# PSUM bank layout for the transpose, key and query staging, with the semaphore waits around key spreading

A Trainium2 kernel in raw Bass, reviewed for correctness before it was run.

## The reference

~~~python
import numpy as np
import jax
import jax.numpy as jnp
def _softmax(x, axis=-1):
    return jax.nn.softmax(x, axis=axis)
def _gelu(x):
    return jax.nn.gelu(x, approximate=True)
def _silu(x):
    return jax.nn.silu(x)
def _sigmoid(x):
    return jax.nn.sigmoid(x)
def _layernorm(x, axis=-1, eps=1e-05):
    m = jnp.mean(x, axis=axis, keepdims=True)
    v = jnp.var(x, axis=axis, keepdims=True)
    return (x - m) / jnp.sqrt(v + eps)
def _scatter_add(tgt, idx, src, axis=0):
    return tgt.at[idx].add(src)
def _segment_sum(src, seg, n):
    return jax.ops.segment_sum(src, seg, n)
kernel_name = 'mk_adj_seq_d1_adj_r2_60f6d4'
def setup_inputs(seed: int=0):
    np.random.seed(seed)
    _w = jnp.asarray
    def _rec_inputs():
        import jax
        import jax.numpy as jnp
        _gk = jax.random.key(seed)
        x = -0.0005207 + 1.001 * jax.random.normal(jax.random.fold_in(_gk, 1), (64, 128, 256), jnp.float32)
        _w = (1.0 + jnp.arange(128, dtype=jnp.float32)) ** (-0.5)
        _w = _w / _w.mean()
        _pij = jnp.clip(0.03125 * _w[:, None] * _w[None, :], 0.0, 1.0)
        _a = jax.random.uniform(jax.random.fold_in(_gk, 2), (64, 128, 128)) < _pij
        adj = _a
        return (x, adj)
    x, adj = _rec_inputs()
    def _L0_gnn_setup():
        import jax, jax.numpy as jnp
        import numpy as np
        HIDDEN = 256
        HEADS = 8
        HEAD_DIM = HIDDEN // HEADS
        D_FF = 4 * HIDDEN
        NEG = -1000000000.0
        def _layernorm(x, g, b, eps=1e-05):
            mu = jnp.mean(x, axis=-1, keepdims=True)
            var = jnp.var(x, axis=-1, keepdims=True)
            return (x - mu) * jax.lax.rsqrt(var + eps) * g + b
        key = jax.random.key(seed)
        ks = jax.random.split(key, 16)
        B, S = (2, 1024)
        s = 1.0 / np.sqrt(HIDDEN)
        inp = {'x': jax.random.normal(ks[0], (B, S, HIDDEN), dtype=jnp.float32), 'adj_mask': jax.random.bernoulli(ks[1], 0.5, (B, S, S)), 'ln1_g': jnp.ones((HIDDEN,), jnp.float32), 'ln1_b': jnp.zeros((HIDDEN,), jnp.float32), 'ln2_g': jnp.ones((HIDDEN,), jnp.float32), 'ln2_b': jnp.zeros((HIDDEN,), jnp.float32), 'Wq': jax.random.uniform(ks[2], (HIDDEN, HIDDEN), jnp.float32, -s, s), 'bq': jnp.zeros((HIDDEN,), jnp.float32), 'Wk': jax.random.uniform(ks[3], (HIDDEN, HIDDEN), jnp.float32, -s, s), 'bk': jnp.zeros((HIDDEN,), jnp.float32), 'Wv': jax.random.uniform(ks[4], (HIDDEN, HIDDEN), jnp.float32, -s, s), 'bv': jnp.zeros((HIDDEN,), jnp.float32), 'Wo': jax.random.uniform(ks[5], (HIDDEN, HIDDEN), jnp.float32, -s, s), 'bo': jnp.zeros((HIDDEN,), jnp.float32), 'W1': jax.random.uniform(ks[6], (HIDDEN, D_FF), jnp.float32, -s, s), 'b1': jnp.zeros((D_FF,), jnp.float32), 'W2': jax.random.uniform(ks[7], (D_FF, HIDDEN), jnp.float32, -1.0 / np.sqrt(D_FF), 1.0 / np.sqrt(D_FF)), 'b2': jnp.zeros((HIDDEN,), jnp.float32)}
        return inp
    _L0_gnn_all = _L0_gnn_setup()
    _L0_gnn_in = {k: v for k, v in _L0_gnn_all.items() if k in ('ln1_g', 'ln1_b', 'ln2_g', 'ln2_b', 'Wq', 'bq', 'Wk', 'bk', 'Wv', 'bv', 'Wo', 'bo', 'W1', 'b1', 'W2', 'b2')}
    del _L0_gnn_all
    return {'x': x, 'adj': adj, 'L0_gnn_ln1_g': _L0_gnn_in['ln1_g'], 'L0_gnn_ln1_b': _L0_gnn_in['ln1_b'], 'L0_gnn_ln2_g': _L0_gnn_in['ln2_g'], 'L0_gnn_ln2_b': _L0_gnn_in['ln2_b'], 'L0_gnn_Wq': _L0_gnn_in['Wq'], 'L0_gnn_bq': _L0_gnn_in['bq'], 'L0_gnn_Wk': _L0_gnn_in['Wk'], 'L0_gnn_bk': _L0_gnn_in['bk'], 'L0_gnn_Wv': _L0_gnn_in['Wv'], 'L0_gnn_bv': _L0_gnn_in['bv'], 'L0_gnn_Wo': _L0_gnn_in['Wo'], 'L0_gnn_bo': _L0_gnn_in['bo'], 'L0_gnn_W1': _L0_gnn_in['W1'], 'L0_gnn_b1': _L0_gnn_in['b1'], 'L0_gnn_W2': _L0_gnn_in['W2'], 'L0_gnn_b2': _L0_gnn_in['b2']}
def reference(x, adj, L0_gnn_ln1_g, L0_gnn_ln1_b, L0_gnn_ln2_g, L0_gnn_ln2_b, L0_gnn_Wq, L0_gnn_bq, L0_gnn_Wk, L0_gnn_bk, L0_gnn_Wv, L0_gnn_bv, L0_gnn_Wo, L0_gnn_bo, L0_gnn_W1, L0_gnn_b1, L0_gnn_W2, L0_gnn_b2):
    import jax
    import jax.numpy as jnp
    def _L0_gnn_ref(x, adj_mask, ln1_g, ln1_b, ln2_g, ln2_b, Wq, bq, Wk, bk, Wv, bv, Wo, bo, W1, b1, W2, b2):
        import jax, jax.numpy as jnp
        import numpy as np
        HIDDEN = 256
        HEADS = 8
        HEAD_DIM = HIDDEN // HEADS
        D_FF = 4 * HIDDEN
        NEG = -1000000000.0
        def _layernorm(x, g, b, eps=1e-05):
            mu = jnp.mean(x, axis=-1, keepdims=True)
            var = jnp.var(x, axis=-1, keepdims=True)
            return (x - mu) * jax.lax.rsqrt(var + eps) * g + b
        B, S, H = x.shape
        nx = _layernorm(x, ln1_g, ln1_b)
        q = (nx @ Wq + bq).reshape(B, S, HEADS, HEAD_DIM)
        k = (nx @ Wk + bk).reshape(B, S, HEADS, HEAD_DIM)
        v = (nx @ Wv + bv).reshape(B, S, HEADS, HEAD_DIM)
        scores = jnp.einsum('bqhd,bkhd->bhqk', q, k) / np.sqrt(HEAD_DIM)
        scores = jnp.where(adj_mask[:, None, :, :], scores, NEG)
        attn = jax.nn.softmax(scores, axis=-1)
        out = jnp.einsum('bhqk,bkhd->bqhd', attn, v).reshape(B, S, H)
        out = out @ Wo + bo
        x = x + out
        nx = _layernorm(x, ln2_g, ln2_b)
        mlp = jax.nn.gelu(nx @ W1 + b1, approximate=False) @ W2 + b2
        return x + mlp
    x = _L0_gnn_ref(x, adj, L0_gnn_ln1_g, L0_gnn_ln1_b, L0_gnn_ln2_g, L0_gnn_ln2_b, L0_gnn_Wq, L0_gnn_bq, L0_gnn_Wk, L0_gnn_bk, L0_gnn_Wv, L0_gnn_bv, L0_gnn_Wo, L0_gnn_bo, L0_gnn_W1, L0_gnn_b1, L0_gnn_W2, L0_gnn_b2)
    return x
_drawn_inputs = setup_inputs
def setup_inputs(seed=0):
    import zlib
    import numpy as np
    out = dict(_drawn_inputs(seed))
    spreads = {'L0_gnn_ln1_g': (1.0, 0.2),
     'L0_gnn_ln1_b': (0.0, 0.1),
     'L0_gnn_ln2_g': (1.0, 0.2),
     'L0_gnn_ln2_b': (0.0, 0.387),
     'L0_gnn_bq': (0.0, 0.8),
     'L0_gnn_bk': (0.0, 0.8),
     'L0_gnn_bv': (0.0, 0.1),
     'L0_gnn_bo': (0.0, 0.1),
     'L0_gnn_b1': (0.0, 0.1),
     'L0_gnn_b2': (0.0, 0.1)}
    factors = {}
    for name, (base, spread) in spreads.items():
        noise = np.random.default_rng([zlib.crc32(name.encode()), seed]).standard_normal(out[name].shape)
        drawn = base * np.exp(spread * noise) if base else spread * noise
        out[name] = jnp.asarray(drawn.astype(out[name].dtype))
    for name, factor in factors.items():
        out[name] = (out[name] * factor).astype(out[name].dtype)
    return out
~~~

## The kernel before

This version failed with a data race:

~~~text
PsumBankConflict: PSUM bank conflict (core 0): DVE READ(bank1) and the earlier Activation READ(bank1) both use PSUM bank 1, partitions 0-31, and nothing orders them: the earlier instruction is Activation instruction #20 and engine DVE is only synchronized with Activation instructions through #19. Two engines may not access one 2048-byte PSUM bank within the same 32-partition quadrant at the same time, reads included and whether or not their bytes overlap (here partitions 0-127 on Activation and 0-127 on DVE): the bank is one single-ported RAM per partition and the hardware does not arbitrate. On trn2 the NEFF runs to completion and NRT reports TRAINIUM_NC_ERROR_TYPE_PSUM_COLLISION (NRT_EXEC_COMPLETED_WITH_ERR, code 1004), a colliding read can return corrupted data and a colliding Activation or DVE write is mostly dropped; measured for every pairing of a PE write, an Activation read or write and a DVE read or write in one block, clean across quadrants and across banks. Order the two with a semaphore wait, or put them on different banks. (neuron-cc's scheduler fences such pairs, in a pass concourse does not run; Tile serializes the accesses to each PSUM bank.)
Prior Instruction I-357 : ACT Activation out=[dt.float32r@k_halves_set+256:[[1024, 128], [1, 256]]] in=[dt.float32@bank1_set+256:[[512, 128], [1, 256]], dt.float32@qkv_bias_set+3:[[6, 128], [1, 1]], 1, 0] func=ActivationFunctionType.Identity  update:S[k_hi_done]++1
[cut]
~~~

~~~python
import concourse.bass as bass
from concourse import mybir
from contextlib import ExitStack
FP32 = mybir.dt.float32
F32R = mybir.dt.float32r
U8 = mybir.dt.uint8
ALU = mybir.AluOpType
ACT = mybir.ActivationFunctionType
P = 128
EPS = 1e-5
MASKED = 1e30
def build_gnn_layer(nc, x, adj, ln1_g, ln1_b, ln2_g, ln2_b, wq, bq, wk, bk, wv, bv, wo, bo,
                    w1, b1, w2, b2, out):
    G, S, H = x.shape
    HEADS = 8
    D = H // HEADS
    FF = w1.shape[1]
    KT = H // P
    HPT = P // D
    FT = FF // P
    PAIRS = G // 2
    T2 = 2 * S
    BG = 4
    TB = BG * S
    BLOCKS = G // BG
    SCALE = float(D) ** -0.5
    assert S == P and H == 2 * P and HPT == 4 and FT == 8
    ctx = ExitStack()
    with ctx:
        def sb(name, shape, dt=FP32):
            return ctx.enter_context(nc.sbuf_tensor(name, shape, dt))
        def sem(name):
            return ctx.enter_context(nc.semaphore(name))
        xs = sb("xs", [P, G, H])
        adj_u8 = sb("adj_u8", [P, G, S], U8)
        first_f32 = sb("first_f32", [P, 3 * KT * H])
        qkv_raw = first_f32[:, :].rearrange("p (n k c) -> p n k c", n=3, k=KT)
        wqkv_hi = sb("wqkv_hi", [P, 3, KT, H], F32R)
        wqkv_lo = sb("wqkv_lo", [P, 3, KT, H], F32R)
        wo_sb = sb("wo_sb", [P, KT, H])
        wo_hi = sb("wo_hi", [P, KT, H], F32R)
        wo_lo = sb("wo_lo", [P, KT, H], F32R)
        w1_hi = sb("w1_hi", [P, KT, FF], F32R)
        w1_lo = sb("w1_lo", [P, KT, FF], F32R)
        w2_hi = sb("w2_hi", [P, FT, H], F32R)
        w2_lo = sb("w2_lo", [P, FT, H], F32R)
        GW = FF * KT // H
        LATE = (G - 2 * GW) // 2
        w1_raw = xs[:, G - 2 * GW:G - GW, :].rearrange("p (k g) c -> p k (g c)", k=KT)
        w2_raw = xs[:, G - GW:G, :]
        ln_cols = sb("ln_cols", [P, 4, KT])
        bias_cols = sb("bias_cols", [P, 3, KT])
        b1_cols = sb("b1_cols", [P, FT])
        qkv_bias = sb("qkv_bias", [P, 3, KT])
        mlp_bias = sb("mlp_bias", [P, FT])
        bv_wide = sb("bv_wide", [P, KT, P])
        bo_rows = sb("bo_rows", [P, H])
        b2_rows = sb("b2_rows", [P, H])
        out_bias = sb("out_bias", [P, H])
        ident = sb("ident", [P, P])
        minus_half = sb("minus_half", [P, BG])
        stats = sb("stats", [P, 2, 6])
        mv = sb("mv", [P, 2, 2])
        var_eps = sb("var_eps", [P, 2])
        rstd = sb("rstd", [P, 2])
        nx = sb("nx", [P, 2, H])
        nt_hi = sb("nt_hi", [P, KT, T2], F32R)
        nt_lo = sb("nt_lo", [P, KT, T2], F32R)
        q_hi = sb("q_hi", [P, KT, T2], F32R)
        q_lo = sb("q_lo", [P, KT, T2], F32R)
        k_halves = sb("k_halves", [P, 2, KT, T2], F32R)
        kz_all = sb("kz_all", [P, 2 * KT * HPT * T2], F32R)
        kz = kz_all[:, :].rearrange("p (u k j t) -> p u k j t", u=2, k=KT, j=HPT)
        v_sb = sb("v_sb", [P, 2, H])
        mask_add = sb("mask_add", [P, 2, S])
        z_all = sb("z_all", [P, HEADS * S])
        z_neg = z_all[:, :].rearrange("p (h k) -> p h k", h=HEADS)
        min_z = sb("min_z", [P, HEADS])
        e_sb = sb("e_sb", [P, HEADS, S])
        sums = sb("sums", [P, HEADS])
        rinv = sb("rinv", [P, HEADS])
        p_sb = sb("p_sb", [P, HEADS, S])
        pT = sb("pT", [P, HEADS, S])
        oT_hi = sb("oT_hi", [P, KT, S], F32R)
        oT_lo = sb("oT_lo", [P, KT, S], F32R)
        stats2 = sb("stats2", [P, BG, 6])
        mv2 = sb("mv2", [P, BG, 2])
        var_eps2 = sb("var_eps2", [P, BG])
        rstd2 = sb("rstd2", [P, BG])
        nx2 = first_f32[:, 0:BG * H].rearrange("p (g c) -> p g c", g=BG)
        h_sb = z_all[:, :].rearrange("p (u t) -> p u t", u=2)
        n2_even = sb("n2_even", [P, 2, KT, TB], F32R)
        part = 2 * KT * TB
        n2_odd = kz_all[:, 0:part].rearrange("p (u k t) -> p u k t", u=2, k=KT)
        h_hi = kz_all[:, part:part + 2 * TB].rearrange("p (u t) -> p u t", u=2)
        h_lo = kz_all[:, part + 2 * TB:part + 4 * TB].rearrange("p (u t) -> p u t", u=2)
        n2_hi = [n2_even[:, 0, :, :], n2_odd[:, 0, :, :]]
        n2_lo = [n2_even[:, 1, :, :], n2_odd[:, 1, :, :]]
        bank = [ctx.enter_context(nc.psum_tensor(f"bank{n}", [P, 512], FP32)) for n in range(8)]
        q_ps = bank[0][:, :].rearrange("p (k t) -> p k t", k=KT)
        tk_ps = bank[1][:, :].rearrange("p (k t) -> p k t", k=KT)
        v_ps = bank[2][:, :].rearrange("p (g c) -> p g c", g=2)
        s_ps = [bank[3 + k][:, :].rearrange("p (h k) -> p h k", h=HPT) for k in range(KT)]
        pt_ps = [bank[5 + k][:, :].rearrange("p (h q) -> p h q", h=HPT) for k in range(KT)]
        o_ps = bank[7][:, 0:H].rearrange("p (k q) -> p k q", k=KT)
        wo_ps = bank[7][:, H:2 * H]
        t2_ps = [bank[k] for k in range(KT)]
        h_ps = [bank[2], bank[3]]
        y_ps = [bank[4 + j][:, 0:H] for j in range(BG)]
        wait_taken = sem("wait_taken")
        x_in = sem("x_in")
        adj_in = sem("adj_in")
        qkv_in = sem("qkv_in")
        small_in = sem("small_in")
        rows_in = sem("rows_in")
        wo_in = sem("wo_in")
        mlp_in = sem("mlp_in")
        out_done = sem("out_done")
        id_zero = sem("id_zero")
        consts = sem("consts")
        kz_zero = sem("kz_zero")
        w_hi = sem("w_hi")
        w_lo = sem("w_lo")
        mlp_hi = sem("mlp_hi")
        mlp_lo = sem("mlp_lo")
        bias_mm = sem("bias_mm")
        bias_done = sem("bias_done")
        bv_done = sem("bv_done")
        bo_mm = sem("bo_mm")
        bo_done = sem("bo_done")
        stats_done = sem("stats_done")
        mv_done = sem("mv_done")
        var_done = sem("var_done")
        rstd_done = sem("rstd_done")
        nx_done = sem("nx_done")
        mask_done = sem("mask_done")
        xb_done = sem("xb_done")
        t_done = sem("t_done")
        hi_done = sem("hi_done")
        lo_done = sem("lo_done")
        k_mm = sem("k_mm")
        q0_mm = sem("q0_mm")
        q_mm = sem("q_mm")
        v_mm = sem("v_mm")
        k_hi_done = sem("k_hi_done")
        k_lo_done = sem("k_lo_done")
        kz_in = sem("kz_in")
        q_hi_done = sem("q_hi_done")
        q_lo_done = sem("q_lo_done")
        wo_hi_done = sem("wo_hi_done")
        wo_lo_done = sem("wo_lo_done")
        v_out = sem("v_out")
        s_mm = sem("s_mm")
        z_done = sem("z_done")
        e_done = sem("e_done")
        rinv_done = sem("rinv_done")
        p_done = sem("p_done")
        pt_mm = sem("pt_mm")
        pt_first = sem("pt_first")
        pt_even = sem("pt_even")
        pt_odd = sem("pt_odd")
        pv_mm = sem("pv_mm")
        o_hi_done = sem("o_hi_done")
        o_lo_done = sem("o_lo_done")
        wo_mm = sem("wo_mm")
        x1_done = sem("x1_done")
        stats2_done = sem("stats2_done")
        mv2_done = sem("mv2_done")
        var2_done = sem("var2_done")
        rstd2_done = sem("rstd2_done")
        nx2_done = sem("nx2_done")
        xb2_done = sem("xb2_done")
        t2_mm = sem("t2_mm")
        n2_hi_done = sem("n2_hi_done")
        n2_lo_done = sem("n2_lo_done")
        w1_mm = sem("w1_mm")
        gelu_done = sem("gelu_done")
        h_hi_done = sem("h_hi_done")
        h_lo_done = sem("h_lo_done")
        w2_mm = sem("w2_mm")
        y_out = sem("y_out")
        def wait(eng, s, value):
            if not isinstance(value, int) or value > 0:
                eng.wait_ge(s, value)
        def apart(dve):
            dve.sem_inc(wait_taken, 1)
        block = ctx.enter_context(nc.Block())
        @block.sync
        def _(sp):
            x_pairs = x.rearrange("g p c -> p g c")
            out_blocks = out.rearrange("g p c -> p g c")
            def load_pair(i):
                wait(sp, x_in, 16 * i)
                sp.dma_start(xs[:, bass.ts(i, 2), :], x_pairs[:, bass.ts(i, 2), :]).then_inc(x_in, 16)
            def spread_keys(i):
                wait(sp, k_hi_done, KT * i + KT)
                wait(sp, k_lo_done, KT * i + KT)
                wait(sp, s_mm, 4 * i)
                wait(sp, kz_in, 16 * HPT * i)
                for j in range(HPT):
                    q = slice(D * j, D * j + D)
                    sp.dma_start(kz[q, :, :, j, :].rearrange("p u k t -> p (u k) t").bitcast(FP32),
                                 k_halves[q, :, :, :].rearrange("p u k t -> p (u k) t").bitcast(FP32)).then_inc(kz_in, 16)
            load_pair(0)
            sp.dma_start(adj_u8[:, :, :], adj).then_inc(adj_in, 16)
            load_pair(1)
            sp.dma_start(wo_sb[:, :, :], wo.rearrange("(k p) n -> p k n", p=P)).then_inc(wo_in, 16)
            sp.dma_start(w1_raw, w1.rearrange("(k p) n -> p k n", p=P)).then_inc(mlp_in, 16)
            sp.dma_start(w2_raw, w2.rearrange("(f p) n -> p f n", p=P)).then_inc(mlp_in, 16)
            load_pair(2)
            sp.wait_ge(kz_zero, 1)
            spread_keys(0)
            with nc.sync.Fori(3, LATE) as i:
                load_pair(i)
                spread_keys(i - 2)
            sp.wait_ge(mlp_lo, KT + 1)
            sp.wait_ge(bias_mm, 2)
            with nc.sync.Fori(LATE, PAIRS) as i:
                load_pair(i)
                spread_keys(i - 2)
            spread_keys(PAIRS - 2)
            spread_keys(PAIRS - 1)
            with nc.sync.Fori(0, BLOCKS) as t:
                sp.wait_ge(y_out, BG * t + BG)
                sp.dma_start(out_blocks[:, bass.ts(t, BG), :], xs[:, bass.ts(t, BG), :])\
                    .then_inc(out_done, 16)
            sp.wait_ge(out_done, 16 * BLOCKS)
        @block.gpsimd
        def _(pool):
            nc.gpsimd.memset(ident[:, :], 0.0).then_inc(id_zero, 1)
            pool.wait_ge(id_zero, 1)
            nc.gpsimd.affine_select(out=ident[:, :], in_=ident[:, :], compare_op=ALU.not_equal,
                                    fill=1.0, base=0, pattern=[[-1, P]], channel_multiplier=1)\
                .then_inc(consts, 1)
            nc.gpsimd.memset(minus_half[:, :], -0.5).then_inc(consts, 1)
            pool.wait_ge(consts, 2)
            for n, row in enumerate((bo, b2)):
                dst = (bo_rows, b2_rows)[n]
                nc.gpsimd.dma_start(dst[:, :], row.partition_broadcast(P)).then_inc(rows_in, 16)
            def inv_std(i):
                wait(pool, var_done, i + 1)
                wait(pool, nx_done, i)
                nc.gpsimd.tensor_tensor(rstd[:, :], var_eps[:, :], minus_half[:, 0:2], ALU.pow)\
                    .then_inc(rstd_done, 1)
            def normalise(g):
                for k in range(KT):
                    wait(pool, rinv_done, 2 * g + k + 1)
                    wait(pool, pt_mm, 2 * g)
                    hs = slice(HPT * k, HPT * k + HPT)
                    nc.gpsimd.tensor_tensor(p_sb[:, hs, :], e_sb[:, hs, :],
                                            rinv[:, hs].unsqueeze(2).to_broadcast([P, HPT, S]),
                                            ALU.mult).then_inc(p_done, 1)
            def add_out_bias(i):
                wait(pool, nx_done, i + 1)
                nc.gpsimd.tensor_tensor(xs[:, bass.ts(i, 2), :], xs[:, bass.ts(i, 2), :],
                                        out_bias[:, :].unsqueeze(1).to_broadcast([P, 2, H]),
                                        ALU.add).then_inc(xb_done, 1)
            def inv_std2(t):
                wait(pool, var2_done, t + 1)
                nc.gpsimd.tensor_tensor(rstd2[:, :], var_eps2[:, :], minus_half[:, :], ALU.pow)\
                    .then_inc(rstd2_done, 1)
            def pair(i, ahead):
                normalise(2 * i)
                if ahead >= 1:
                    add_out_bias(i + 1)
                if ahead >= 2:
                    inv_std(i + 2)
                if ahead == 0:
                    inv_std2(0)
                normalise(2 * i + 1)
            inv_std(0)
            inv_std(1)
            pool.wait_ge(bo_done, 1)
            add_out_bias(0)
            pair(0, 2)
            with nc.gpsimd.Fori(1, PAIRS - 2) as i:
                pair(i, 2)
            pair(PAIRS - 2, 1)
            pair(PAIRS - 1, 0)
            def add_mlp_bias(t):
                wait(pool, nx2_done, t + 1)
                nc.gpsimd.tensor_tensor(xs[:, bass.ts(t, BG), :], xs[:, bass.ts(t, BG), :],
                                        b2_rows[:, :].unsqueeze(1).to_broadcast([P, BG, H]),
                                        ALU.add).then_inc(xb2_done, 1)
            add_mlp_bias(0)
            with nc.gpsimd.Fori(1, BLOCKS) as t:
                inv_std2(t)
                add_mlp_bias(t)
        @block.scalar
        def _(act):
            for n, w in enumerate((wq, wk, wv)):
                act.dma_start(qkv_raw[:, n, :, :], w.rearrange("(k p) n -> p k n", p=P))\
                    .then_inc(qkv_in, 16)
            for n, v in enumerate((ln1_g, ln1_b, ln2_g, ln2_b)):
                act.dma_start(ln_cols[:, n, :], v).then_inc(small_in, 16)
            for n, v in enumerate((bq, bk, bv)):
                act.dma_start(bias_cols[:, n, :], v).then_inc(small_in, 16)
            act.dma_start(b1_cols[:, :], b1).then_inc(small_in, 16)
            act.wait_ge(qkv_in, 48)
            act.wait_ge(small_in, 128)
            for n in range(3):
                for k in range(KT):
                    nc.scalar.activation(wqkv_hi[:, n, k, :], qkv_raw[:, n, k, :], ACT.Copy,
                                         scale=ln_cols[:, 0, k:k + 1]).then_inc(w_hi, 1)
            def upper_half(i):
                wait(act, t_done, i + 1)
                wait(act, q_mm, i)
                nc.scalar.activation(nt_hi[:, :, :], tk_ps, ACT.Copy).then_inc(hi_done, 1)
            def keys_hi(i):
                wait(act, k_mm, i + 1)
                wait(act, kz_in, 16 * HPT * i)
                for k in range(KT):
                    nc.scalar.activation(k_halves[:, 0, k, :], tk_ps[:, k, :], ACT.Identity,
                                         bias=qkv_bias[:, 1, k:k + 1]).then_inc(k_hi_done, 1)
            def queries_hi(i, k):
                wait(act, q0_mm if k == 0 else q_mm, i + 1)
                wait(act, s_mm, 4 * i)
                nc.scalar.activation(q_hi[:, k, :], q_ps[:, k, :], ACT.Identity,
                                     bias=qkv_bias[:, 0, k:k + 1]).then_inc(q_hi_done, 1)
            def masks(i):
                wait(act, z_done, 2 * HEADS * i)
                nc.scalar.activation(mask_add[:, :, :], adj_u8[:, bass.ts(i, 2), :], ACT.Copy,
                                     scale=MASKED, bias=-MASKED).then_inc(mask_done, 1)
            def heads_hi(g):
                wait(act, pv_mm, g + 1)
                wait(act, wo_mm, g)
                nc.scalar.activation(oT_hi[:, :, :], o_ps, ACT.Copy).then_inc(o_hi_done, 1)
            def values(i):
                wait(act, v_mm, i + 1)
                wait(act, pv_mm, 2 * i)
                nc.scalar.activation(v_sb[:, :, :], v_ps, ACT.Copy).then_inc(v_out, 1)
            def exps(g, heads):
                for h in heads:
                    wait(act, z_done, HEADS * g + h + 1)
                    if h == 0:
                        wait(act, p_done, 2 * g)
                    nc.scalar.activation(e_sb[:, h, :], z_neg[:, h, :], ACT.Exp,
                                         bias=min_z[:, h:h + 1], scale=-1.0,
                                         accum_out=sums[:, h:h + 1]).then_inc(e_done, 1)
            def weights_out(g, k, out_sem):
                wait(act, pt_mm, 2 * g + k + 1)
                wait(act, pv_mm, g)
                nc.scalar.activation(pT[:, HPT * k:HPT * k + HPT, :], pt_ps[k], ACT.Copy).then_inc(out_sem, 1)
            def pair(i, first, last):
                if not last:
                    upper_half(i + 1)
                exps(2 * i, range(HPT))
                if not first:
                    weights_out(2 * i - 1, 0, pt_first)
                exps(2 * i, range(HPT, HEADS))
                if not first:
                    heads_hi(2 * i - 1)
                if not last:
                    keys_hi(i + 1)
                values(i)
                exps(2 * i + 1, range(HEADS))
                if not last:
                    masks(i + 1)
                weights_out(2 * i, 0, pt_first)
                weights_out(2 * i, 1, pt_even)
                if not last:
                    queries_hi(i + 1, 0)
                heads_hi(2 * i)
                if not last:
                    queries_hi(i + 1, 1)
            def upper_half2(t, par):
                for k in range(KT):
                    wait(act, t2_mm, KT * t + k + 1)
                    wait(act, w1_mm, FT * (t - 1))
                    nc.scalar.activation(n2_hi[par][:, k, :], t2_ps[k][:, :], ACT.Copy)\
                        .then_inc(n2_hi_done, 1)
            upper_half(0)
            act.wait_ge(bias_done, 1)
            keys_hi(0)
            queries_hi(0, 0)
            queries_hi(0, 1)
            act.wait_ge(adj_in, 16)
            masks(0)
            act.wait_ge(wo_in, 16)
            nc.scalar.activation(wo_hi[:, :, :], wo_sb[:, :, :], ACT.Copy).then_inc(wo_hi_done, 1)
            act.wait_ge(mlp_in, 32)
            for k in range(KT):
                nc.scalar.activation(w1_hi[:, k, :], w1_raw[:, k, :], ACT.Copy,
                                     scale=ln_cols[:, 2, k:k + 1]).then_inc(mlp_hi, 1)
            nc.scalar.activation(w2_hi[:, :, :], w2_raw, ACT.Copy).then_inc(mlp_hi, 1)
            pair(0, True, False)
            with nc.scalar.Fori(1, PAIRS - 1) as i:
                pair(i, False, False)
            pair(PAIRS - 1, False, True)
            upper_half2(0, 0)
            weights_out(G - 1, 0, pt_first)
            heads_hi(G - 1)
            def gelu(t, f):
                wait(act, w1_mm, FT * t + f + 1)
                wait(act, h_lo_done, FT * t + f - 1)
                nc.scalar.activation(h_sb[:, f % 2, :], h_ps[f % 2][:, :], ACT.Gelu,
                                     bias=mlp_bias[:, f:f + 1]).then_inc(gelu_done, 1)
            def mlp_block(t, par, last):
                for f in range(FT):
                    gelu(t, f)
                    if f == 4 and not last:
                        upper_half2(t + 1, 1 - par)
            mlp_block(0, 0, False)
            with nc.scalar.Fori(0, (BLOCKS - 2) // 2) as u:
                mlp_block(2 * u + 1, 1, False)
                mlp_block(2 * u + 2, 0, False)
            mlp_block(BLOCKS - 1, 1, True)
        @block.vector
        def _(dve):
            nc.vector.memset(kz_all[:, :].bitcast(FP32), 0.0).then_inc(kz_zero, 1)
            def pair_stats(i):
                wait(dve, x_in, 16 * i + 16)
                for j in range(2):
                    nc.vector.bn_stats(stats[:, j, :], xs[:, 2 * i + j, :]).then_inc(stats_done, 1)
                for j in range(2):
                    wait(dve, stats_done, 2 * i + j + 1)
                    apart(dve)
                    nc.vector.bn_aggr(mv[:, j, :], stats[:, j, :]).then_inc(mv_done, 1)
                wait(dve, mv_done, 2 * i + 2)
                wait(dve, rstd_done, i)
                nc.vector.tensor_scalar(var_eps[:, :], mv[:, :, 1], EPS, None, ALU.add)\
                    .then_inc(var_done, 1)
            def pair_norm(i):
                wait(dve, rstd_done, i + 1)
                wait(dve, t_done, i)
                for j in range(2):
                    last = nc.vector.tensor_scalar(nx[:, j, :], xs[:, 2 * i + j, :], mv[:, j, 0:1],
                                                   rstd[:, j:j + 1], ALU.subtract, ALU.mult)
                last.then_inc(nx_done, 1)
            def scores(g, j):
                wait(dve, e_done, HEADS * g)
                for h in range(HEADS):
                    if h % HPT == 0:
                        wait(dve, s_mm, 2 * g + h // HPT + 1)
                        apart(dve)
                    nc.vector.tensor_tensor_reduce(
                        out=z_neg[:, h, :], in0=s_ps[h // HPT][:, h % HPT, :], in1=mask_add[:, j, :],
                        scale=-SCALE, scalar=3e38, op0=ALU.add, op1=ALU.min,
                        accum_out=min_z[:, h:h + 1]).then_inc(z_done, 1)
            def reciprocals(g, k):
                wait(dve, e_done, HEADS * g + HPT * (k + 1))
                hs = slice(HPT * k, HPT * k + HPT)
                nc.vector.reciprocal(rinv[:, hs], sums[:, hs]).then_inc(rinv_done, 1)
            def weights_out(i):
                g = 2 * i + 1
                wait(dve, pt_mm, 2 * g + 2)
                wait(dve, pv_mm, g)
                nc.vector.tensor_copy(pT[:, HPT:HEADS, :], pt_ps[1]).then_inc(pt_odd, 1)
            def heads_lo(g):
                wait(dve, o_hi_done, g + 1)
                wait(dve, wo_mm, g)
                nc.vector.tensor_tensor(oT_lo[:, :, :], o_ps, oT_hi[:, :, :].bitcast(FP32),
                                        ALU.subtract).then_inc(o_lo_done, 1)
            def residual(i, g):
                wait(dve, wo_mm, g + 1)
                wait(dve, xb_done, i + 1)
                nc.vector.tensor_tensor(xs[:, g, :], wo_ps, xs[:, g, :], ALU.add).then_inc(x1_done, 1)
            def lower_half(i):
                wait(dve, hi_done, i + 1)
                wait(dve, q_mm, i)
                nc.vector.tensor_tensor(nt_lo[:, :, :], tk_ps, nt_hi[:, :, :].bitcast(FP32), ALU.subtract)\
                    .then_inc(lo_done, 1)
            def keys_lo(i):
                wait(dve, kz_in, 16 * HPT * i)
                for k in range(KT):
                    wait(dve, k_hi_done, KT * i + k + 1)
                    nc.vector.scalar_tensor_tensor(
                        out=k_halves[:, 1, k, :], in0=tk_ps[:, k, :], scalar=qkv_bias[:, 1, k:k + 1],
                        in1=k_halves[:, 0, k, :].bitcast(FP32), op0=ALU.add, op1=ALU.subtract)\
                        .then_inc(k_lo_done, 1)
            def queries_lo(i, k):
                wait(dve, q_hi_done, KT * i + k + 1)
                wait(dve, s_mm, 4 * i)
                nc.vector.scalar_tensor_tensor(
                    out=q_lo[:, k, :], in0=q_ps[:, k, :], scalar=qkv_bias[:, 0, k:k + 1],
                    in1=q_hi[:, k, :].bitcast(FP32), op0=ALU.add, op1=ALU.subtract).then_inc(q_lo_done, 1)
            dve.wait_ge(consts, 2)
            pair_stats(0)
            pair_norm(0)
            dve.wait_ge(qkv_in, 48)
            dve.wait_ge(small_in, 128)
            for n in range(3):
                for k in range(KT):
                    dve.wait_ge(w_hi, n * KT + k + 1)
                    nc.vector.scalar_tensor_tensor(
                        out=wqkv_lo[:, n, k, :], in0=qkv_raw[:, n, k, :], scalar=ln_cols[:, 0, k:k + 1],
                        in1=wqkv_hi[:, n, k, :].bitcast(FP32), op0=ALU.mult, op1=ALU.subtract).then_inc(w_lo, 1)
            dve.wait_ge(bias_mm, 1)
            bias_ps = bank[7]
            nc.vector.tensor_tensor(qkv_bias[:, :, :], bias_ps[:, 0:3 * KT].rearrange("p (n k) -> p n k", n=3),
                                    bias_cols[:, :, :], ALU.add).then_inc(bias_done, 1)
            lower_half(0)
            dve.wait_ge(bias_done, 1)
            for k in range(KT):
                last = nc.vector.tensor_scalar(bv_wide[:, k, :], ident[:, :], 0.0, qkv_bias[:, 2, k:k + 1],
                                               ALU.mult, ALU.add)
            last.then_inc(bv_done, 1)
            keys_lo(0)
            pair_stats(1)
            pair_norm(1)
            queries_lo(0, 0)
            queries_lo(0, 1)
            dve.wait_ge(wo_hi_done, 1)
            nc.vector.tensor_tensor(wo_lo[:, :, :], wo_sb[:, :, :], wo_hi[:, :, :].bitcast(FP32), ALU.subtract)\
                .then_inc(wo_lo_done, 1)
            dve.wait_ge(rows_in, 32)
            dve.wait_ge(bo_mm, 1)
            nc.vector.tensor_tensor(out_bias[:, :], wo_ps, bo_rows[:, :], ALU.add).then_inc(bo_done, 1)
            dve.wait_ge(mlp_in, 32)
            for k in range(KT):
                dve.wait_ge(mlp_hi, k + 1)
                nc.vector.scalar_tensor_tensor(
                    out=w1_lo[:, k, :], in0=w1_raw[:, k, :], scalar=ln_cols[:, 2, k:k + 1],
                    in1=w1_hi[:, k, :].bitcast(FP32), op0=ALU.mult, op1=ALU.subtract).then_inc(mlp_lo, 1)
            dve.wait_ge(mlp_hi, KT + 1)
            nc.vector.tensor_tensor(w2_lo[:, :, :], w2_raw, w2_hi[:, :, :].bitcast(FP32), ALU.subtract)\
                .then_inc(mlp_lo, 1)
            dve.wait_ge(bias_mm, 2)
            nc.vector.tensor_tensor(mlp_bias[:, :], bias_ps[:, 3 * KT:3 * KT + FT], b1_cols[:, :], ALU.add)\
                .then_inc(bias_done, 1)
            def block_stats(t):
                for j in range(BG):
                    nc.vector.bn_stats(stats2[:, j, :], xs[:, BG * t + j, :]).then_inc(stats2_done, 1)
                for j in range(BG):
                    wait(dve, stats2_done, BG * t + j + 1)
                    apart(dve)
                    nc.vector.bn_aggr(mv2[:, j, :], stats2[:, j, :]).then_inc(mv2_done, 1)
                wait(dve, mv2_done, BG * t + BG)
                nc.vector.tensor_scalar(var_eps2[:, :], mv2[:, :, 1], EPS, None, ALU.add)\
                    .then_inc(var2_done, 1)
            def block_norm(t):
                wait(dve, rstd2_done, t + 1)
                wait(dve, t2_mm, KT * t)
                for j in range(BG):
                    last = nc.vector.tensor_scalar(nx2[:, j, :], xs[:, BG * t + j, :], mv2[:, j, 0:1],
                                                   rstd2[:, j:j + 1], ALU.subtract, ALU.mult)
                last.then_inc(nx2_done, 1)
            def lower_half2(t, par):
                for k in range(KT):
                    wait(dve, n2_hi_done, KT * t + k + 1)
                    nc.vector.tensor_tensor(n2_lo[par][:, k, :], t2_ps[k][:, :],
                                            n2_hi[par][:, k, :].bitcast(FP32), ALU.subtract)\
                        .then_inc(n2_lo_done, 1)
            def halves(t, f):
                u = f % 2
                wait(dve, gelu_done, FT * t + f + 1)
                wait(dve, w2_mm, FT * t + f - 1)
                nc.vector.tensor_copy(h_hi[:, u, :], h_sb[:, u, :]).then_inc(h_hi_done, 1)
                wait(dve, h_hi_done, FT * t + f + 1)
                nc.vector.tensor_tensor(h_lo[:, u, :], h_sb[:, u, :], h_hi[:, u, :].bitcast(FP32),
                                        ALU.subtract).then_inc(h_lo_done, 1)
            def outputs(t):
                wait(dve, w2_mm, FT * t + FT)
                wait(dve, xb2_done, t + 1)
                for j in range(BG):
                    nc.vector.tensor_tensor(xs[:, BG * t + j, :], y_ps[j], xs[:, BG * t + j, :], ALU.add)\
                        .then_inc(y_out, 1)
            def mlp_block(t, par, first, last):
                for f in range(FT):
                    halves(t, f)
                    if f == 0 and not first:
                        outputs(t - 1)
                    if f == 1 and not last:
                        block_stats(t + 1)
                    if f == 2 and not last:
                        block_norm(t + 1)
                    if f == 4 and not last:
                        lower_half2(t + 1, 1 - par)
            def pair(i, first, ahead):
                if ahead >= 1:
                    lower_half(i + 1)
                wait(dve, mask_done, i + 1)
                scores(2 * i, 0)
                if not first:
                    weights_out(i - 1)
                reciprocals(2 * i, 0)
                if not first:
                    heads_lo(2 * i - 1)
                reciprocals(2 * i, 1)
                if ahead >= 1:
                    keys_lo(i + 1)
                if ahead == 0:
                    block_stats(0)
                scores(2 * i + 1, 1)
                if not first:
                    residual(i - 1, 2 * i - 1)
                if ahead >= 2:
                    pair_stats(i + 2)
                if ahead == 0:
                    block_norm(0)
                reciprocals(2 * i + 1, 0)
                reciprocals(2 * i + 1, 1)
                if ahead >= 2:
                    pair_norm(i + 2)
                if ahead >= 1:
                    queries_lo(i + 1, 0)
                heads_lo(2 * i)
                if ahead >= 1:
                    queries_lo(i + 1, 1)
                residual(i, 2 * i)
            pair(0, True, 2)
            with nc.vector.Fori(1, PAIRS - 2) as i:
                pair(i, False, 2)
            pair(PAIRS - 2, False, 1)
            pair(PAIRS - 1, False, 0)
            lower_half2(0, 0)
            weights_out(PAIRS - 1)
            heads_lo(G - 1)
            residual(PAIRS - 1, G - 1)
            mlp_block(0, 0, True, False)
            with nc.vector.Fori(0, (BLOCKS - 2) // 2) as u:
                mlp_block(2 * u + 1, 1, False, False)
                mlp_block(2 * u + 2, 0, False, False)
            mlp_block(BLOCKS - 1, 1, False, True)
            outputs(BLOCKS - 1)
        @block.tensor
        def _(pe):
            def split_product(dst, hi, lo, rhs_hi, rhs_lo, ks):
                terms = [(a, b, k) for a, b in ((hi, rhs_hi), (hi, rhs_lo), (lo, rhs_hi)) for k in ks]
                for n, (a, b, k) in enumerate(terms):
                    mm = nc.tensor.matmul(dst, a(k), b(k), start=(n == 0), stop=(n == len(terms) - 1))
                return mm
            def transposed(i):
                wait(pe, nx_done, i + 1)
                wait(pe, k_lo_done, KT * i)
                for j in range(2):
                    for k in range(KT):
                        mm = nc.tensor.transpose(tk_ps[:, k, j * S:(j + 1) * S],
                                                 nx[:, j, k * P:(k + 1) * P], ident[:, :])
                mm.then_inc(t_done, 1)
            def project(n, dst, m):
                cols = slice(m * P, (m + 1) * P)
                return split_product(dst[:, m, :], lambda k: wqkv_hi[:, n, k, cols],
                                     lambda k: wqkv_lo[:, n, k, cols],
                                     lambda k: nt_hi[:, k, :], lambda k: nt_lo[:, k, :], range(KT))
            def keys(i):
                wait(pe, hi_done, i + 1)
                wait(pe, lo_done, i + 1)
                project(1, tk_ps, 0)
                project(1, tk_ps, 1).then_inc(k_mm, 1)
            def queries(i, m):
                if m == 0:
                    wait(pe, q_lo_done, KT * i)
                project(0, q_ps, m).then_inc(q0_mm if m == 0 else q_mm, 1)
            def values(i):
                wait(pe, v_out, i)
                for j in range(2):
                    toks = slice(j * S, (j + 1) * S)
                    mm = split_product(v_ps[:, j, :], lambda k: nt_hi[:, k, toks],
                                       lambda k: nt_lo[:, k, toks], lambda k: wqkv_hi[:, 2, k, :],
                                       lambda k: wqkv_lo[:, 2, k, :], range(KT))
                mm.then_inc(v_mm, 1)
            def scores(g, j):
                wait(pe, z_done, HEADS * g)
                toks = slice(j * S, (j + 1) * S)
                for k in range(KT):
                    split_product(s_ps[k], lambda k: q_hi[:, k, toks], lambda k: q_lo[:, k, toks],
                                  lambda k: kz[:, 0, k, :, toks], lambda k: kz[:, 1, k, :, toks], [k])\
                        .then_inc(s_mm, 1)
            def weights_transposed(i, g, j):
                for k in range(KT):
                    wait(pe, p_done, 2 * g + k + 1)
                    if k == 0:
                        wait(pe, pt_first, g)
                    elif j == 0:
                        wait(pe, pt_odd, i)
                    else:
                        wait(pe, pt_even, i + 1)
                    for h in range(HPT):
                        mm = nc.tensor.transpose(pt_ps[k][:, h, :], p_sb[:, HPT * k + h, :], ident[:, :])
                    mm.then_inc(pt_mm, 1)
            def weighted_values(i, g, j):
                wait(pe, v_out, i + 1)
                wait(pe, pt_first, g + 1)
                wait(pe, pt_even if j == 0 else pt_odd, i + 1)
                wait(pe, x1_done, g)
                for h in range(HEADS):
                    mm = nc.tensor.matmul(o_ps[D * (h % HPT):D * (h % HPT) + D, h // HPT, :],
                                          v_sb[:, j, D * h:D * h + D], pT[:, h, :], start=True, stop=True)
                mm.then_inc(pv_mm, 1)
            def out_projection(g):
                wait(pe, o_hi_done, g + 1)
                wait(pe, o_lo_done, g + 1)
                split_product(wo_ps, lambda k: oT_hi[:, k, :], lambda k: oT_lo[:, k, :],
                              lambda k: wo_hi[:, k, :], lambda k: wo_lo[:, k, :], range(KT)).then_inc(wo_mm, 1)
            def pair(i, first, ahead):
                wait(pe, q_hi_done, KT * i + KT)
                wait(pe, q_lo_done, KT * i + KT)
                wait(pe, kz_in, 16 * HPT * i + 16 * HPT)
                scores(2 * i, 0)
                if not first:
                    weights_transposed(i - 1, 2 * i - 1, 1)
                if ahead >= 1:
                    keys(i + 1)
                if not first:
                    weighted_values(i - 1, 2 * i - 1, 1)
                scores(2 * i + 1, 1)
                if not first:
                    out_projection(2 * i - 1)
                if ahead >= 1:
                    values(i + 1)
                if ahead == 0:
                    transposed2(0)
                weights_transposed(i, 2 * i, 0)
                if ahead >= 1:
                    queries(i + 1, 0)
                weighted_values(i, 2 * i, 0)
                if ahead >= 1:
                    queries(i + 1, 1)
                if ahead >= 2:
                    transposed(i + 2)
                out_projection(2 * i)
            pe.wait_ge(consts, 2)
            transposed(0)
            pe.wait_ge(qkv_in, 48)
            pe.wait_ge(small_in, 128)
            bias_ps = bank[7]
            for n in range(3):
                for m in range(KT):
                    for k in range(KT):
                        mm = nc.tensor.matmul(bias_ps[:, n * KT + m:n * KT + m + 1],
                                              qkv_raw[:, n, k, m * P:(m + 1) * P], ln_cols[:, 1, k:k + 1],
                                              start=(k == 0), stop=(k == KT - 1))
            mm.then_inc(bias_mm, 1)
            pe.wait_ge(w_lo, 3 * KT)
            keys(0)
            values(0)
            queries(0, 0)
            queries(0, 1)
            transposed(1)
            pe.wait_ge(wo_in, 16)
            pe.wait_ge(bv_done, 1)
            for k in range(KT):
                mm = nc.tensor.matmul(wo_ps, bv_wide[:, k, :], wo_sb[:, k, :], start=(k == 0), stop=(k == KT - 1))
            mm.then_inc(bo_mm, 1)
            pe.wait_ge(mlp_in, 32)
            pe.wait_ge(bo_done, 1)
            for f in range(FT):
                for k in range(KT):
                    mm = nc.tensor.matmul(bias_ps[:, 3 * KT + f:3 * KT + f + 1], w1_raw[:, k, f * P:(f + 1) * P],
                                          ln_cols[:, 3, k:k + 1], start=(k == 0), stop=(k == KT - 1))
            mm.then_inc(bias_mm, 1)
            def transposed2(t):
                wait(pe, nx2_done, t + 1)
                wait(pe, n2_lo_done, KT * t)
                for k in range(KT):
                    for j in range(BG):
                        mm = nc.tensor.transpose(t2_ps[k][:, j * S:(j + 1) * S],
                                                 nx2[:, j, k * P:(k + 1) * P], ident[:, :])
                    mm.then_inc(t2_mm, 1)
            def up(t, par, f):
                if f == 0:
                    wait(pe, n2_lo_done, KT * t + KT)
                wait(pe, gelu_done, FT * t + f - 1)
                cols = slice(f * P, (f + 1) * P)
                split_product(h_ps[f % 2][:, :], lambda k: w1_hi[:, k, cols], lambda k: w1_lo[:, k, cols],
                              lambda k: n2_hi[par][:, k, :], lambda k: n2_lo[par][:, k, :], range(KT))\
                    .then_inc(w1_mm, 1)
            def down(t, f):
                wait(pe, h_lo_done, FT * t + f + 1)
                u = f % 2
                for j in range(BG):
                    if f == 0:
                        wait(pe, y_out, BG * (t - 1) + j + 1)
                    toks = slice(j * S, (j + 1) * S)
                    for n, (a, b) in enumerate(((h_hi, w2_hi), (h_hi, w2_lo), (h_lo, w2_hi))):
                        mm = nc.tensor.matmul(y_ps[j], a[:, u, toks], b[:, f, :],
                                              start=(f == 0 and n == 0), stop=(f == FT - 1 and n == 2))
                mm.then_inc(w2_mm, 1)
            def mlp_block(t, par, last):
                for f in range(FT):
                    if f > 0:
                        up(t, par, f)
                        down(t, f - 1)
                    if f == 4 and not last:
                        transposed2(t + 1)
                if not last:
                    up(t + 1, 1 - par, 0)
                down(t, FT - 1)
            pe.wait_ge(bias_done, 2)
            pe.wait_ge(wo_lo_done, 1)
            pair(0, True, 2)
            with nc.tensor.Fori(1, PAIRS - 2) as i:
                pair(i, False, 2)
            pair(PAIRS - 2, False, 1)
            pair(PAIRS - 1, False, 0)
            weights_transposed(PAIRS - 1, G - 1, 1)
            pe.wait_ge(z_done, HEADS * G)
            up(0, 0, 0)
            weighted_values(PAIRS - 1, G - 1, 1)
            out_projection(G - 1)
            pe.wait_ge(x1_done, G)
            mlp_block(0, 0, False)
            with nc.tensor.Fori(0, (BLOCKS - 2) // 2) as u:
                mlp_block(2 * u + 1, 1, False)
                mlp_block(2 * u + 2, 0, False)
            mlp_block(BLOCKS - 1, 1, True)
def kernel(**inputs):
    import numpy as np
    import concourse.bacc as bacc
    from concourse import mybir
    from concourse.bass_utils import run_bass_kernel_spmd
    def columns(v):
        return np.ascontiguousarray(np.asarray(v).reshape(-1, 128).T)
    def plain(v):
        return np.ascontiguousarray(np.asarray(v))
    pre = "L0_gnn_"
    arrays = {
        "x": plain(inputs["x"]),
        "adj": np.ascontiguousarray(np.asarray(inputs["adj"]).transpose(1, 0, 2)),
    }
    for n in ("ln1_g", "ln1_b", "ln2_g", "ln2_b"):
        arrays[n] = columns(inputs[pre + n])
    for n in ("q", "k", "v", "o"):
        arrays["w" + n] = plain(inputs[pre + "W" + n])
        arrays["b" + n] = (plain if n == "o" else columns)(inputs[pre + "b" + n])
    for n in ("1", "2"):
        arrays["w" + n] = plain(inputs[pre + "W" + n])
        arrays["b" + n] = (plain if n == "2" else columns)(inputs[pre + "b" + n])
    nc = bacc.Bacc("TRN2", target_bir_lowering=False, num_devices=1)
    aps = {n: nc.dram_tensor(f"in_{n}", a.shape, mybir.dt.from_np(a.dtype), kind="ExternalInput").ap()
           for n, a in arrays.items()}
    out = nc.dram_tensor("out", arrays["x"].shape, mybir.dt.float32, kind="ExternalOutput").ap()
    build_gnn_layer(nc, out=out, **aps)
    r = run_bass_kernel_spmd(nc, [{f"in_{n}": a for n, a in arrays.items()}], core_ids=[0])
    return r.results[0]["out"]
~~~

## The change

The key and query projections are laid out so that their two 128-channel halves sit in different PSUM banks. ScalarE can then round one half while VectorE computes the low part of the other half or TensorE fills it. The transposed activations take bank 0, and keys and queries alternate over banks 0 and 1, with `k_mm` now counted once per half. On the DMA queue, `spread_keys` keeps only the waits that are not already implied by others, and a semaphore increment sits between the two that remain.

~~~diff
--- before.py
+++ after.py
@@ -96,10 +96,11 @@
         h_lo = kz_all[:, part + 2 * TB:part + 4 * TB].rearrange("p (u t) -> p u t", u=2)
         n2_hi = [n2_even[:, 0, :, :], n2_odd[:, 0, :, :]]
         n2_lo = [n2_even[:, 1, :, :], n2_odd[:, 1, :, :]]
         bank = [ctx.enter_context(nc.psum_tensor(f"bank{n}", [P, 512], FP32)) for n in range(8)]
-        q_ps = bank[0][:, :].rearrange("p (k t) -> p k t", k=KT)
-        tk_ps = bank[1][:, :].rearrange("p (k t) -> p k t", k=KT)
+        t_ps = bank[0][:, :].rearrange("p (k t) -> p k t", k=KT)
+        k_ps = [bank[1][:, 0:T2], bank[0][:, 0:T2]]
+        q_ps = [bank[0][:, 0:T2], bank[1][:, 0:T2]]
         v_ps = bank[2][:, :].rearrange("p (g c) -> p g c", g=2)
         s_ps = [bank[3 + k][:, :].rearrange("p (h k) -> p h k", h=HPT) for k in range(KT)]
         pt_ps = [bank[5 + k][:, :].rearrange("p (h q) -> p h q", h=HPT) for k in range(KT)]
         o_ps = bank[7][:, 0:H].rearrange("p (k q) -> p k q", k=KT)
@@ -107,8 +108,9 @@
         t2_ps = [bank[k] for k in range(KT)]
         h_ps = [bank[2], bank[3]]
         y_ps = [bank[4 + j][:, 0:H] for j in range(BG)]
         wait_taken = sem("wait_taken")
+        sp_wait_taken = sem("sp_wait_taken")
         x_in = sem("x_in")
         adj_in = sem("adj_in")
         qkv_in = sem("qkv_in")
         small_in = sem("small_in")
@@ -192,12 +194,11 @@
             def load_pair(i):
                 wait(sp, x_in, 16 * i)
                 sp.dma_start(xs[:, bass.ts(i, 2), :], x_pairs[:, bass.ts(i, 2), :]).then_inc(x_in, 16)
             def spread_keys(i):
-                wait(sp, k_hi_done, KT * i + KT)
                 wait(sp, k_lo_done, KT * i + KT)
+                sp.sem_inc(sp_wait_taken, 1)
                 wait(sp, s_mm, 4 * i)
-                wait(sp, kz_in, 16 * HPT * i)
                 for j in range(HPT):
                     q = slice(D * j, D * j + D)
                     sp.dma_start(kz[q, :, :, j, :].rearrange("p u k t -> p (u k) t").bitcast(FP32),
                                  k_halves[q, :, :, :].rearrange("p u k t -> p (u k) t").bitcast(FP32)).then_inc(kz_in, 16)
@@ -304,19 +305,19 @@
                                          scale=ln_cols[:, 0, k:k + 1]).then_inc(w_hi, 1)
             def upper_half(i):
                 wait(act, t_done, i + 1)
                 wait(act, q_mm, i)
-                nc.scalar.activation(nt_hi[:, :, :], tk_ps, ACT.Copy).then_inc(hi_done, 1)
+                nc.scalar.activation(nt_hi[:, :, :], t_ps, ACT.Copy).then_inc(hi_done, 1)
             def keys_hi(i):
-                wait(act, k_mm, i + 1)
                 wait(act, kz_in, 16 * HPT * i)
                 for k in range(KT):
-                    nc.scalar.activation(k_halves[:, 0, k, :], tk_ps[:, k, :], ACT.Identity,
+                    wait(act, k_mm, KT * i + k + 1)
+                    nc.scalar.activation(k_halves[:, 0, k, :], k_ps[k], ACT.Identity,
                                          bias=qkv_bias[:, 1, k:k + 1]).then_inc(k_hi_done, 1)
             def queries_hi(i, k):
                 wait(act, q0_mm if k == 0 else q_mm, i + 1)
                 wait(act, s_mm, 4 * i)
-                nc.scalar.activation(q_hi[:, k, :], q_ps[:, k, :], ACT.Identity,
+                nc.scalar.activation(q_hi[:, k, :], q_ps[k], ACT.Identity,
                                      bias=qkv_bias[:, 0, k:k + 1]).then_inc(q_hi_done, 1)
             def masks(i):
                 wait(act, z_done, 2 * HEADS * i)
                 nc.scalar.activation(mask_add[:, :, :], adj_u8[:, bass.ts(i, 2), :], ACT.Copy,
@@ -457,23 +458,23 @@
                 nc.vector.tensor_tensor(xs[:, g, :], wo_ps, xs[:, g, :], ALU.add).then_inc(x1_done, 1)
             def lower_half(i):
                 wait(dve, hi_done, i + 1)
                 wait(dve, q_mm, i)
-                nc.vector.tensor_tensor(nt_lo[:, :, :], tk_ps, nt_hi[:, :, :].bitcast(FP32), ALU.subtract)\
+                nc.vector.tensor_tensor(nt_lo[:, :, :], t_ps, nt_hi[:, :, :].bitcast(FP32), ALU.subtract)\
                     .then_inc(lo_done, 1)
             def keys_lo(i):
                 wait(dve, kz_in, 16 * HPT * i)
                 for k in range(KT):
                     wait(dve, k_hi_done, KT * i + k + 1)
                     nc.vector.scalar_tensor_tensor(
-                        out=k_halves[:, 1, k, :], in0=tk_ps[:, k, :], scalar=qkv_bias[:, 1, k:k + 1],
+                        out=k_halves[:, 1, k, :], in0=k_ps[k], scalar=qkv_bias[:, 1, k:k + 1],
                         in1=k_halves[:, 0, k, :].bitcast(FP32), op0=ALU.add, op1=ALU.subtract)\
                         .then_inc(k_lo_done, 1)
             def queries_lo(i, k):
                 wait(dve, q_hi_done, KT * i + k + 1)
                 wait(dve, s_mm, 4 * i)
                 nc.vector.scalar_tensor_tensor(
-                    out=q_lo[:, k, :], in0=q_ps[:, k, :], scalar=qkv_bias[:, 0, k:k + 1],
+                    out=q_lo[:, k, :], in0=q_ps[k], scalar=qkv_bias[:, 0, k:k + 1],
                     in1=q_hi[:, k, :].bitcast(FP32), op0=ALU.add, op1=ALU.subtract).then_inc(q_lo_done, 1)
             dve.wait_ge(consts, 2)
             pair_stats(0)
             pair_norm(0)
@@ -621,27 +622,27 @@
                     mm = nc.tensor.matmul(dst, a(k), b(k), start=(n == 0), stop=(n == len(terms) - 1))
                 return mm
             def transposed(i):
                 wait(pe, nx_done, i + 1)
-                wait(pe, k_lo_done, KT * i)
+                wait(pe, q_lo_done, KT * (i - 1) + 1)
                 for j in range(2):
                     for k in range(KT):
-                        mm = nc.tensor.transpose(tk_ps[:, k, j * S:(j + 1) * S],
+                        mm = nc.tensor.transpose(t_ps[:, k, j * S:(j + 1) * S],
                                                  nx[:, j, k * P:(k + 1) * P], ident[:, :])
                 mm.then_inc(t_done, 1)
             def project(n, dst, m):
                 cols = slice(m * P, (m + 1) * P)
-                return split_product(dst[:, m, :], lambda k: wqkv_hi[:, n, k, cols],
+                return split_product(dst[m], lambda k: wqkv_hi[:, n, k, cols],
                                      lambda k: wqkv_lo[:, n, k, cols],
                                      lambda k: nt_hi[:, k, :], lambda k: nt_lo[:, k, :], range(KT))
             def keys(i):
                 wait(pe, hi_done, i + 1)
                 wait(pe, lo_done, i + 1)
-                project(1, tk_ps, 0)
-                project(1, tk_ps, 1).then_inc(k_mm, 1)
+                for m in range(KT):
+                    project(1, k_ps, m).then_inc(k_mm, 1)
             def queries(i, m):
                 if m == 0:
-                    wait(pe, q_lo_done, KT * i)
+                    wait(pe, k_lo_done, KT * i + KT)
                 project(0, q_ps, m).then_inc(q0_mm if m == 0 else q_mm, 1)
             def values(i):
                 wait(pe, v_out, i)
                 for j in range(2):
~~~

## The check

The check is the build for the chip, then a run in the instruction-level simulator with its race detector on. The run must end, and the outputs must be finite and agree with the reference within bounds. The ways it can end:

A. it passes
B. a data race: two accesses to the same memory (SBUF, PSUM or DRAM) that nothing orders, a PSUM bank conflict among them
C. a semaphore race: a wait that different increments can meet, or an increment or clear that is not ordered with a wait and can change what the wait sees
D. deadlock or hang: instructions wait on each other for ever, whether the build finds the cycle, the simulator stops, or the run times out
E. NaN or inf turns up in an output or on the way
F. wrong values: finite, but they differ from the reference by more than the check allows
G. a read of memory that was never written or still holds another tile's data, or an access out of bounds
H. the build refuses the kernel: no space, an operand or instruction that the hardware rules do not allow, or a check of the builder such as low-precision accumulation
I. the chip stops the program with an error

## The review, before the run

**Banks 0 and 1, most at risk.** The order of uses per pair i is as follows.
- Bank 0 holds `t_ps`, then `k_ps[1]`, then `q_ps[0]`, then the next `t_ps`.
- Bank 1 holds `k_ps[0]`, then `q_ps[1]`, then the next `k_ps[0]`.

Each handover was checked.
- t to k, bank 0: `keys(i)` waits for `hi_done` and `lo_done` at i+1, so both readers have finished.
- The two key halves: ACT reads bank 1 at `k_mm` 2i+1 while PE writes bank 0. DVE reads bank 1 after `k_hi_done` 2i+1 while ACT reads bank 0. DVE reads bank 0 only after `k_hi_done` 2i+2. The old clash on one bank is gone.
- k to q, both banks: `wait(pe, k_lo_done, KT * i + KT)` covers DVE and, through `k_hi_done`, ACT.
- The two query halves: ACT and DVE read bank 0 while PE or ACT uses bank 1.
- q to t, bank 0: `wait(pe, q_lo_done, KT * (i - 1) + 1)` is exactly `queries_lo(i-1, 0)`. For i=0 it is -1 and skipped. For i=1 it is 1.
- q to k, bank 1: `pair(i)` waits for `q_lo_done` 2i+2 before it reaches `keys(i+1)`.
- Into the MLP: `transposed2(0)` writes banks 0 and 1. The first wait of `pair(PAIRS-1)` (`q_lo_done` 64) covers both.

**Cycles.**
- `queries(i+1,0)` needs `keys_lo(i+1)`, which needs ACT's `keys_hi(i+1)`. That sits behind `heads_hi(2i-1)`, which needs `weighted_values(2i-1)`, and PE issues that earlier.
- `transposed(i+2)` needs `queries_lo(i+1,0)`. That follows `pair_norm(i+2)` on DVE, and `pair_norm(i+2)` needs only `t_done` i+2.
- At start-up, `transposed(1)` needs `nx_done` 2 and `q_lo_done` 1. Both come before DVE's `bo_mm` wait. No cycle was found.

**Counts.** `k_mm` rises by 2 per pair, and ACT waits for 2i+1 and 2i+2. `q0_mm` and `q_mm` each rise by 1. `q_lo_done` rises by 2. PE issues `transposed` for 0, 1 and then 2 to 31.

**`spread_keys`, the place that deserves the least trust.** The waits on `k_hi_done` and `kz_in` are gone, so SP relies on transitive order.
- `k_lo_done` 2i+2 implies that DVE passed `wait(dve, k_hi_done, KT * i + k + 1)` for both k. ACT's half of `k_halves` is therefore written.
- `k_lo_done` 2i+2 also implies that DVE passed `wait(dve, kz_in, 16 * HPT * i)`. `s_mm` 4i implies that PE passed `kz_in` 64i before the scores of pair i-1. All four earlier DMAs have landed before new ones are issued.
- PE, ACT and DVE have all passed their waits for 64i by then, so no old wait can be met by new increments.
- The added `sp.sem_inc(sp_wait_taken, 1)` has one writer and no waiter. It follows the pattern of `wait_taken` on DVE.

**Buffers.**
- `nt_hi` and `nt_lo` are rewritten after `q_mm`, which follows keys, values and queries on PE.
- `k_halves` is rewritten after `kz_in` 64i, and `q_hi` and `q_lo` after `s_mm` 4i.

**Other banks, unchanged; the handovers listed here were not reached by the earlier failing run.**
- Banks 3 and 4: PE waits for `z_done` 8g.
- Banks 5 and 6: `pt_first`, and `pt_even`/`pt_odd` alternating, match their readers.
- Bank 7: `x1_done`, `o_hi_done` and `o_lo_done` order all three engines.
- MLP banks 2 and 3 follow `gelu_done`, and banks 4 to 7 follow `y_out`. Their first use is covered by `z_done` 512 and `x1_done` 64.

**Accumulation.** Under the zero-region rule on the Trainium skill's PSUM page, a start clears the written-bits of the whole bank. Each key or query group closes before another starts in its bank, so nothing is lost.

**Shapes and numerics.** `k_ps[k]`, `q_ps[k]` and `dst[m]` are [128, 256] fp32, matching their partners, and each fits in one bank. The arithmetic is the same as before. A fully masked row gives a uniform softmax, as in the reference.

The residual doubt is a detector that does not follow order through a third engine, or a numeric bound on code that the earlier run never reached.

Chances: A 0.83, B 0.06, C 0.03, D 0.02, E 0.01, F 0.03, G 0.005, H 0.01, I 0.005.

Forecast: A.

## The result

The version passed the check.

## Why

**The old conflict.** The earlier run decides this part. It failed with "DVE READ(bank1) and the earlier Activation READ(bank1)". The ACT instruction it printed writes `k_halves_set+256` from `bank1_set+256`, which is the second key half. It increments `k_hi_done`. DVE's `keys_lo` for the first half had waited only for the first half's increment, yet both halves lay in bank 1.

The new line `k_ps = [bank[1][:, 0:T2], bank[0][:, 0:T2]]` separates them. While ACT reads bank 0, DVE reads bank 1. DVE enters bank 0 only after `wait(dve, k_hi_done, KT * i + k + 1)` with k=1, which is ACT's second read. Keeping both halves in one bank with the same waits would keep the conflict, however disjoint the columns.

**PE against ACT.** `k_mm` now rises once per half, and ACT waits for `KT * i + k + 1`. For i=0 that is 1, then 2. PE may then write bank 0 while ACT reads bank 1. With the old single increment per pair, the second wait of pair 0 would ask for 2. The next increment comes from `keys(1)`, which lies behind PE's wait for `q_hi_done` in `pair(0)`. ACT would raise that only after the stuck wait, so the slip ends in a deadlock (not run).

The old query halves also shared a bank: `q0_mm` released ACT on bank 0 while PE went on to write the other half there. By the PSUM page of the Trainium skill, that pairing collides too. The first error hid whether the detector would have reported it (not run).

**Reuse of banks 0 and 1.** The step from the transpose to the keys in bank 0 rests on the unchanged waits for `hi_done` and `lo_done` in `keys`. Three more waits carry the rest of the cycle.
- `queries` waits for `k_lo_done` at 2i+2. Both key halves have then been read by DVE, and by ACT before it.
- `transposed(i)` waits for `KT * (i - 1) + 1`, which is `queries_lo(i-1, 0)`, the last reader of bank 0. One less would let the transpose overwrite bank 0 under DVE's read.
- `pair(i)` waits for `q_lo_done` 2i+2 before `keys(i+1)` writes bank 1.

The swap of order in `q_ps` allows the +1. With query half 0 in bank 1, the transpose would have to wait for the second half.

**The waits taken out of `spread_keys`.** `k_lo_done` 2i+2 means that DVE passed its `k_hi_done` waits, so ACT's halves are written. It also means that DVE passed `wait(dve, kz_in, 16 * HPT * i)`. `s_mm` 4i means that PE finished the scores of pairs 0 to i-1, hence passed `kz_in` 64i. ACT passed the same value in `keys_hi(i)`. So trip i's increments cannot satisfy any earlier wait on `kz_in`. Dropping the `s_mm` wait as well would let the DMAs overwrite `kz` while PE still reads it.

**Not settled.** The bank split, the removed waits and `sp.sem_inc(sp_wait_taken, 1)` came in one change. No run isolates the increment or the removed waits, so neither what the increment does nor whether it is needed is shown. The pass also does not give the numeric margin.

## On a chip

The pass leaves open the real accuracy of `ACT.Exp` and `ACT.Gelu` on the chip: the Trainium skill's ScalarE page describes them as table fits with an error budget, and no chip output is shown. The PSUM page says that a collision on the chip is reported as an error and spoils data; the race detector found none here, but no chip run is shown.

## The review in hindsight

The forecast was right. The deciding step was walking banks 0 and 1 through transpose, keys, queries and the next transpose, and naming for each handover the wait that covers the last reader, above all that `KT * (i - 1) + 1` "is exactly `queries_lo(i-1, 0)`". The argument that `k_lo_done` and `s_mm` stand in for the removed waits was worked out with values for all three engines that wait on `kz_in`.

There are three slips, without consequence. The first wait of `pair(PAIRS-1)` on PE is on `q_hi_done`; `q_lo_done` 64 is its second. `z_done` 512 does not cover the first MLP use of bank 2, whose last reader is ACT's `values(31)`: of ACT's counts, DVE's last scores wait only for `e_done` 504, which ACT reaches before that read, and their `s_mm` waits bring no more, since PE had by then passed only `v_out` 31. PE's earlier wait for `v_out` 32 in `weighted_values` covers it. In the cycle check the review says "`pair_norm(i+2)` needs only `t_done` i+2". The function also has `wait(dve, rstd_done, i + 1)`, which is i+3 for that call. GpSimd raises it in `inv_std(i+2)`, which stands behind `normalise(2i)` and `add_out_bias(i+1)`. These need `rinv_done` for graph 2i, `pt_mm` 4i, `nx_done` i+2 and `var_done` i+3. All of them are issued before DVE reaches `pair_norm(i+2)` or before PE reaches `transposed(i+2)`, so no cycle closes. The review left that path unchecked.

## What to carry to other kernels

When two engines work in a staggered way on two halves of a PSUM tile, put the halves in different banks; the earlier run shows that two reads of disjoint columns in one bank already count as a conflict. When banks are then reused by several stages, write down the order of uses of each bank and name the wait that covers the last reader at every handover. Before taking out a wait as implied, check that each remaining wait really passes through the engine that made it, and that the increments which the old waits on a shared counter count have all landed before new ones are issued.
